# A change to a kernel

A Trainium2 kernel in Tile for eight cores. Each change is traced through the code before it is run; then its result is given, and at the end why.

## The inputs

From the reference program:

~~~python
kernel_name = 'mk_macaron_d1_jaxref_r8_c641a3'
~~~

The reference program's inputs, by name, type and shape, before any split over the cores:

~~~text
L0_attn_x: bfloat16 [4, 1024, 128]
L0_attn_gamma: bfloat16 [128]
L0_attn_w_q: bfloat16 [128, 1024]
L0_attn_w_kv: bfloat16 [128, 2048]
L0_attn_null_kv: bfloat16 [16, 4, 64]
L0_attn_q_scale: bfloat16 [64]
L0_attn_k_scale: bfloat16 [64]
L0_attn_w_out: bfloat16 [1024, 128]
L0_ffn_Wc: bfloat16 [128, 32, 4]
L0_ffn_bc: bfloat16 [32, 4]
L0_ffn_W1: bfloat16 [32, 4, 128, 32]
L0_ffn_b1: bfloat16 [32, 4, 32]
L0_ffn_W2: bfloat16 [32, 4, 128, 32]
L0_ffn_b2: bfloat16 [32, 4, 128]
~~~

## The kernel

This version passes the check below. Lines that stand in the diff are not repeated here, as marked.

~~~python
# ... lines 1 to 4 stand in the diff
from concourse.libnrt import PhysicalAddress
from concourse.kernels.custom_comms.operand import DstId, remote_transfer
from concourse.kernels.custom_comms.subchip_allgather import NODE, plan
from concourse.masks import make_identity
A = mybir.AluOpType
F = mybir.ActivationFunctionType
# ... lines 11 to 20 stand in the diff
        "L0_attn_x": (("core_a", "core_b"), "hbm", None),
        "L0_ffn_W1": (("core_a", "core_b", "hbm"), None, None, None),
        "L0_ffn_W2": (("core_a", "core_b", "hbm"), None, None, None),
# ... lines 24 to 63 stand in the diff
        for arm in tc.SwitchCoreId([mybir.EngineType.Pool], n=NODE):
            me = plan(2, arm.node_id_4 & 1)[arm.pa.phys]
            tr = []
            for par, w in enumerate(me.writes):
                pa = PhysicalAddress.from_phys(w.dst)
                src, dst = sends(me.rank, par)
                tr.append(
                    remote_transfer(
                        dst_ids=[DstId(rid=pa.rid, pnc=pa.pnc)],
                        dma_engine_mask=w.engines,
                        remote_sem=sem.sem,
                        src=src,
                        dst=dst,
                    )
                )
            cc.remote_dma_fused(tr)
# ... lines 80 to 147 stand in the diff
            n2 = cc.remote_dma_broadcast_einops(w2[:], w2t[:], remote_sem=s2, repeat="R p f -> S p R f")
            cc.wait_inc(s1, n1, acquire=[w1[:]])
            cc.wait_inc(s2, n2, acquire=[w2[:]])
        w1f = w1[:].rearrange("p r f -> p (r f)")
# ... lines 152 to 166 stand in the diff
            nc.sync.dma_start(
# ... lines 168 to 240 stand in the diff
            for t in range(4):
                nc.vector.bn_stats(st[:, t, :], x[:, t, :])
                nc.vector.bn_aggr(mv[:, t, :], st[:, t, :])
            r = wrk.tile([128, 4], FP, name=name + "r")
            if twice:
                nc.scalar.activation(r[:], mv[:, :, 1], F.Ln, scale=1.0 + EPS, bias=epst[:, 1:2])
            else:
                nc.scalar.activation(r[:], mv[:, :, 1], F.Ln, bias=epst[:, 0:1])
            nc.scalar.activation(r[:], r[:], F.Exp, scale=-0.5)
            xh = wrk.tile([128, 4, 128], BF, name=name + "xh")
            for t in range(4):
                nc.vector.tensor_scalar(
                    xh[:, t, :], x[:, t, :], mv[:, t, 0:1], r[:, t : t + 1], op0=A.subtract, op1=A.mult
                )
            return xh
        def transpose4(src, bank):
            for t in range(4):
                nc.tensor.transpose(bank[:, t, :], src[:, t, :], ident[:])
        def ffn(x, out, name):
            xh = layernorm(x, name, False)
            pt = bankA([128, 4, 128], BF)
            transpose4(xh, pt)
            xT = wrk.tile([128, 512], BF, name=name + "xT")
            nc.scalar.copy(xT[:], pt[:].rearrange("p t c -> p (t c)"))
            pl = bankA([128, 512])
            nc.tensor.matmul(pl[:], lhsT=wc[:], rhs=xT[:], start=True, stop=True)
            lt = wrk.tile([128, 16, 32], FP, name=name + "lt")
            nc.vector.scalar_tensor_tensor(
                lt[:],
                pl[:].rearrange("p (n t) -> p n t", t=32),
                bcf[:, 0:1],
                tie[:].unsqueeze(1).broadcast_to((128, 16, 32)),
                op0=A.add,
                op1=A.add,
            )
            mx = wrk.tile([128, 16], FP, name=name + "mx")
            nc.vector.tensor_reduce(mx[:], lt[:], axis=AX.X, op=A.max)
            pmT = wrk.tile([128, 4, 128], BF, name=name + "pmT")
            nc.vector.tensor_tensor(
                pmT[:].rearrange("p a (g t) -> p (a g) t", t=32),
                lt[:],
                mx[:].unsqueeze(2).broadcast_to((128, 16, 32)),
                op=A.is_equal,
            )
            pp = bankA([128, 4, 128], BF)
            transpose4(pmT, pp)
            pm = wrk.tile([128, 4, 128], BF, name=name + "pm")
            nc.scalar.copy(pm[:], pp[:])
            pt2 = wrk.tile([128, 128, 16], BF, name=name + "pt2")
            for g in range(4):
                bk = (bankO if g % 2 == 0 else bankP)([128, 4, 128])
                for t in range(4):
                    nc.tensor.matmul(
                        bk[:, t, :],
                        lhsT=xh[32 * g : 32 * g + 32, t, :],
                        rhs=pm[32 * g : 32 * g + 32, t, :],
                        start=True,
                        stop=True,
                        tile_position=(32 * g, 0),
                    )
                eng = nc.vector.tensor_copy if g % 2 == 0 else nc.scalar.copy
                eng(pt2[:, :, 4 * g : 4 * g + 4].rearrange("d e t -> d t e"), bk[:])
            rps = wrk.tile([128, 16, 128], BF, name=name + "rps")
            for q in range(4):
                bk = bankA([128, 8, 4, 16])
                nc.tensor.matmul(
                    bk[:].rearrange("p e s n -> p (e s n)"),
                    lhsT=b1[:],
                    rhs=onehot[:, q * 512 : (q + 1) * 512],
                    start=True,
                    stop=False,
                    skip_group_check=True,
                )
                for e in range(8):
                    ee = 8 * q + e
                    nc.tensor.matmul(
                        bk[:, e].rearrange("p s n -> p (s n)"),
                        lhsT=w1f[:, ee * 128 : (ee + 1) * 128],
                        rhs=pt2[:, 4 * ee : 4 * ee + 4, :].rearrange("p s n -> p (s n)"),
                        start=False,
                        stop=(e == 7),
                        skip_group_check=True,
                    )
                for s in range(4):
                    o = hb[32 * s : 32 * s + 32, 8 * q : 8 * q + 8, s, :]
                    i = bk[32 * s : 32 * s + 32, :, s, :]
                    if s % 2 == 0:
                        nc.vector.tensor_scalar_max(o, i, 0.0)
                    else:
                        nc.scalar.activation(o, i, F.Relu)
                b2k = (bankO if q % 2 == 0 else bankP)([128, 8, 4, 16])
                for e in range(8):
                    ee = 8 * q + e
                    nc.tensor.matmul(
                        b2k[:, e].rearrange("p s n -> p (s n)"),
                        lhsT=w2f[:, ee * 128 : (ee + 1) * 128],
                        rhs=hb[:, ee].rearrange("p s n -> p (s n)"),
                        start=True,
                        stop=True,
                    )
                eng = nc.vector.tensor_copy if q % 2 == 0 else nc.scalar.copy
                eng(
                    rps[:, :, 32 * q : 32 * q + 32].rearrange("d n e -> d e n"),
                    b2k[:].rearrange("p e s n -> p (e s) n"),
                )
            rts = wrk.tile([128, 16, 128], BF, name=name + "rts")
            for h in range(4):
                bk = bankA([128, 4, 128], BF)
                for j in range(4):
                    nc.tensor.transpose(bk[:, j, :], rps[:, 4 * h + j, :], ident[:])
                eng = nc.vector.tensor_copy if h % 2 == 0 else nc.scalar.copy
                eng(rts[:, 4 * h : 4 * h + 4, :], bk[:])
            res = bankP([128, 4, 128])
            for t in range(4):
                nc.tensor.matmul(
                    res[:, t, :], lhsT=pmT[:, t, :], rhs=b2[:], start=(t == 0), stop=False, skip_group_check=True
                )
            for g in range(4):
                for t in range(4):
                    nc.tensor.matmul(
                        res[32 * g : 32 * g + 32, t, :],
                        lhsT=pmT[:, t, 32 * g : 32 * g + 32],
                        rhs=rts[:, 4 * g + t, :],
                        start=False,
                        stop=True,
                        tile_position=(0, 32 * g),
                        skip_group_check=True,
# ... lines 368 to 537 stand in the diff
            nc,
            "x2",
            rec[:],
            lambda me, dst: (part[:, dst].rearrange("p t d -> p (t d)"), rec[:, me].rearrange("p t d -> p (t d)")),
        )
        x2 = wrk.tile([128, 4, 128], FP, name="x2")
# ... lines 544 to 550 stand in the diff
            n = cc.remote_dma_broadcast_einops(
                every[:], x3[:].rearrange("p t d -> p (t d)"), remote_sem=so, repeat="R p f -> S p R f"
            )
            cc.wait_inc(so, n, acquire=[every[:]])
        for b in range(4):
            for h in range(2):
                eng = nc.sync if h == 0 else nc.scalar
                eng.dma_start(
                    out=outs[0][b, h * 512 : (h + 1) * 512].rearrange("(t p) d -> p t d", p=128),
                    in_=every[:, 2 * b + h].rearrange("p (t d) -> p t d", d=128),
                )
~~~

## The check

Each version is built for the chip and then run in the instruction-level simulator with its race detector on. The run must end, and the outputs must be finite and agree with the reference within bounds. A version can fail by a data race, a semaphore race, a deadlock, NaN or inf, wrong values, a read of memory that it has not written, or a refusal by the build. The simulator fills memory that was never written with NaN and refuses most reads of bytes that still belong to an earlier tile. Tile gives a tile its slot at its first write; tiles of one tag take their slots in the order in which the code first writes them, while other ready work may be reordered; a deadlock over slots is found when the kernel is built. The race detector takes semaphore waits and drains, with what follows from them, as order. Queue order serves between TensorE's matmuls and transposes, except in the row-tile case below; on another engine it does not order a compute instruction's write after an earlier compute instruction's read, whatever the distance. It also counts as data races, when nothing orders them, two engines on one PSUM bank and 32-partition quadrant, reads included; two matmuls from different row tiles of one tiling mode into one bank and quadrant; and two Pool instructions in which different Q7 cores both read or both write the same 16 partitions, the cores being counted from each operand's start partition. A wait on an engine's compute instruction covers its earlier compute instructions. Most reads of SBUF or PSUM bytes last written under another tensor's name are refused, padding included.

## Change 1, to the kernel above

~~~diff
--- before.py
+++ after.py
@@ -1,4 +1,5 @@
 import math
+import ml_dtypes
 import numpy as np
 import concourse.bass as bass
 from concourse import mybir
@@ -11,10 +12,12 @@
 AX = mybir.AxisListType
 BF = mybir.dt.bfloat16
 FP = mybir.dt.float32
+NPBF = ml_dtypes.bfloat16
 HEADS, DH, N, D = 16, 64, 1024, 128
 SLOTS, PAIRS = 8, 4
-WID = [64, 128, 256, 512, 512, 512, 512, 512]
+KR = DH + 6
 EPS = 1e-5
+NEG = -30000.0
 GROUPS = [list(range(8))]
 def input_shard_spec():
     return {
@@ -24,40 +27,40 @@
     }
 def _slopes():
     start = 2.0 ** (-(2.0 ** (-(math.log2(HEADS) - 3.0))))
-    return np.array([start * start**i for i in range(HEADS)], dtype=np.float32)
-def _bias_cols():
-    cols, n = {}, 0
-    for s in range(SLOTS):
-        w = WID[s]
-        for c in range(N // w):
-            centre = c * w + w // 2
-            for u in range(8):
-                if 128 * u < (c + 1) * w:
-                    key = (s, centre - 128 * u)
-                    if key not in cols:
-                        cols[key] = n
-                        n += 1
-    return cols, n
+    return np.array([start * start**i for i in range(HEADS)], dtype=np.float32).astype(np.float64)
+def _split3(v):
+    hi = v.astype(NPBF)
+    r = v - hi.astype(np.float64)
+    mid = r.astype(NPBF)
+    lo = (r - mid.astype(np.float64)).astype(NPBF)
+    return np.stack([hi, mid, lo], axis=-1)
+AUG = PAIRS * 8 * 2 * 2 * 6
+C_MASK, C_M16, C_SEL, C_NUL, C_END = AUG, AUG + 128, AUG + 144, AUG + 272, AUG + 278
 def _tables():
     sl = _slopes()
-    cols, n = _bias_cols()
+    tab = np.zeros((2, 128, C_END), NPBF)
     p = np.arange(128)
-    bias = np.zeros((2, 128, n), np.float32)
-    for (s, delta), c in cols.items():
-        for h in range(2):
-            bias[h, :, c] = sl[2 * s + h] * (p - delta)
-    i = np.arange(N)
-    nul = np.zeros((2, 4, PAIRS, N), np.float32)
     for h in range(2):
-        for pr in range(PAIRS):
-            for hl in range(2):
-                s = 2 * pr + hl
-                w = WID[s]
-                q0 = (i // w) * w + w // 2
-                for k in range(2):
-                    nul[h, hl * 2 + k, pr] = sl[2 * s + h] * (k - 2 - q0) / 8.0
+        aug = np.ones((128, PAIRS, 8, 2, 2, 6), NPBF)
+        for s in range(SLOTS):
+            for u in range(8):
+                pos = _split3(sl[2 * s + h] * (128.0 * u + p))
+                aug[:, s // 2, u, 0, s % 2, 3:6] = pos
+                aug[:, s // 2, u, 1, s % 2, 0:3] = -pos
+        tab[h, :, :AUG] = aug.reshape(128, AUG)
+        tab[h, :, C_MASK:C_M16] = np.where(p[:, None] > p[None, :], NEG, 0.0).astype(NPBF)
+        row = np.arange(128)
+        tab[h, :, C_M16:C_SEL] = ((row[:, None] // 2) % 16 == np.arange(16)[None]).astype(NPBF)
+        for k in range(2):
+            for s in range(SLOTS):
+                r = k * 8 + s
+                tab[h, r, C_SEL:C_NUL] = ((row // 32 == s // 2) & (row // 16 % 2 == s % 2) & (row % 2 == k)).astype(NPBF)
+                tab[h, r, C_NUL : C_NUL + 3] = 1.0
+                tab[h, r, C_NUL + 3 : C_END] = _split3(np.array(sl[2 * s + h] * (k - 2.0)))
     tie = np.tile((np.arange(32, dtype=np.float32) * np.float32(1e-6 / 31.0))[None], (128, 1))
-    return bias, nul, tie, cols
+    oh = np.zeros((32, 32, 64), NPBF)
+    oh[np.arange(32), np.arange(32)] = 1.0
+    return tab, tie, oh.reshape(32, 2048)
 def _pair_exchange(tc, nc, name, out, sends):
     with tc.collective(replica_groups=GROUPS, shared_outs=[out], sems=1, stream=name) as cc:
         (sem,) = cc.sems
@@ -80,68 +83,57 @@
         cc.wait_inc(sem, 16, acquire=[out])
 def kernel(tc, ins, outs):
     nc = tc.nc
-    bias_np, nul_np, tie_np, bcols = _tables()
-    nbias = bias_np.shape[2]
-    bias_dr = nc.inline_tensor(bias_np, name="bias_tab")
-    nul_dr = nc.inline_tensor(nul_np, name="nul_tab")
+    tab_np, tie_np, oh_np = _tables()
+    tab_dr = nc.inline_tensor(tab_np, name="const_tab")
     tie_dr = nc.inline_tensor(tie_np, name="tie_tab")
-    oh = np.zeros((32, 32, 64), np.float32)
-    oh[np.arange(32), np.arange(32)] = 1.0
-    oh_dr = nc.inline_tensor(oh.reshape(32, 2048), name="oh_tab")
-    m4 = np.zeros((4, 2), np.float32)
-    m4[0:2, 0] = 1.0
-    m4[2:4, 1] = 1.0
-    m4_dr = nc.inline_tensor(m4, name="m4_tab")
+    oh_dr = nc.inline_tensor(oh_np, name="oh_tab")
     pid = nc.partition_id()
     half = pid % 2
     with (
         tc.sbuf_pool(name="cst", bufs=1) as cst,
         tc.sbuf_pool(name="wrk", bufs=1) as wrk,
         tc.sbuf_pool(name="rot", bufs=2) as rot,
-        tc.psum_pool(name="ps", bufs=1) as ps,
     ):
-        def bankA(shape, dt=FP):
-            return ps.tile(shape, dt, tag="A", name="bA", bufs=4)
-        def bankO(shape, dt=FP):
-            return ps.tile(shape, dt, tag="O", name="bO", bufs=2)
-        def bankP(shape, dt=FP):
-            return ps.tile(shape, dt, tag="P", name="bP", bufs=2)
-        def banksB(k, shape, dt=FP):
-            return [(bankO if i % 2 == 0 else bankP)(shape, dt) for i in range(k)]
         x0 = cst.tile([128, 4, 128], BF, name="x0")
+        w1l = cst.tile([128, 512], BF, name="w1l")
+        w2l = cst.tile([128, 512], BF, name="w2l")
         nc.sync.dma_start(out=x0[:], in_=ins["L0_attn_x"][0].rearrange("(t p) d -> p t d", p=128))
-        w1l = cst.tile([128, 512], BF, name="w1l")
         nc.scalar.dma_start(
+            out=w2l[:].rearrange("p (e f) -> p e f", f=32), in_=ins["L0_ffn_W2"].rearrange("e s d f -> d (e s) f")
+        )
+        nc.sync.dma_start(
             out=w1l[:].rearrange("p (e f) -> p e f", f=32), in_=ins["L0_ffn_W1"].rearrange("e s d f -> d (e s) f")
         )
-        w2l = cst.tile([128, 512], BF, name="w2l")
-        nc.sync.dma_start(
-            out=w2l[:].rearrange("p (e f) -> p e f", f=32), in_=ins["L0_ffn_W2"].rearrange("e s d f -> d (e s) f")
-        )
+        nc.scalar.preload_act_table_set("natural_log_exp_and_others")
+        ident = cst.tile([128, 128], BF, name="ident")
+        make_identity(nc, ident[:])
         wc = cst.tile([128, 128], BF, name="wc")
-        nc.scalar.dma_start(out=wc[:], in_=ins["L0_ffn_Wc"].rearrange("d e s -> d (e s)"))
+        nc.sync.dma_start(out=wc[:], in_=ins["L0_ffn_Wc"].rearrange("d e s -> d (e s)"))
         bcb = cst.tile([128, 1], BF, name="bcb")
         nc.sync.dma_start(out=bcb[:], in_=ins["L0_ffn_bc"].rearrange("e (s o) -> (e s) o", o=1))
         tie = cst.tile([128, 32], FP, name="tie")
-        nc.scalar.dma_start(out=tie[:], in_=tie_dr[:])
+        nc.sync.dma_start(out=tie[:], in_=tie_dr[:])
         b1 = cst.tile([32, 128], BF, name="b1")
         nc.sync.dma_start(out=b1[:], in_=ins["L0_ffn_b1"].rearrange("e s f -> e (s f)"))
         onehot = cst.tile([32, 2048], BF, name="onehot")
-        nc.gpsimd.dma_start(out=onehot[:], in_=oh_dr[:])
+        nc.sync.dma_start(out=onehot[:], in_=oh_dr[:])
         b2 = cst.tile([128, 128], BF, name="b2")
-        nc.scalar.dma_start(out=b2[:], in_=ins["L0_ffn_b2"].rearrange("e s d -> (e s) d"))
-        ident = cst.tile([128, 128], BF, name="ident")
-        make_identity(nc, ident[:])
-        nc.scalar.preload_act_table_set("natural_log_exp_and_others")
+        nc.sync.dma_start(out=b2[:], in_=ins["L0_ffn_b2"].rearrange("e s d -> (e s) d"))
+        epst = cst.tile([128, 2], FP, name="epst")
+        nc.vector.memset(epst[:, 0:1], EPS)
+        nc.vector.memset(epst[:, 1:2], EPS * EPS)
         hb = cst.tile([128, 32, 4, 16], BF, name="hb")
-        nc.gpsimd.memset(hb[:], 0.0)
+        nc.vector.memset(hb[:], 0.0)
+        KA = cst.tile([128, SLOTS, N], BF, name="KA")
+        QA = cst.tile([128, SLOTS, N], BF, name="QA")
         w1 = cst.tile([128, 8, 512], BF, name="w1")
         w2 = cst.tile([128, 8, 512], BF, name="w2")
         w2t = cst.tile([128, 512], BF, name="w2t")
-        pw = bankP([128, 4, 128], BF)
-        for e in range(4):
-            nc.tensor.transpose(pw[:, e, :], w2l[:, e * 128 : (e + 1) * 128], ident[:])
-        nc.vector.tensor_copy(w2t[:], pw[:].rearrange("p e d -> p (e d)"))
+        with tc.psum_pool(name="psw", bufs=1) as psw:
+            pw = psw.tile([128, 4, 128], BF, name="pw")
+            for e in range(4):
+                nc.tensor.transpose(pw[:, e, :], w2l[:, e * 128 : (e + 1) * 128], ident[:])
+            nc.scalar.copy(w2t[:], pw[:].rearrange("p e d -> p (e d)"))
         with tc.collective(replica_groups=GROUPS, shared_outs=[w1[:], w2[:]], sems=2, stream="w") as cc:
             s1, s2 = cc.sems
             n1 = cc.remote_dma_broadcast_einops(w1[:], w1l[:], remote_sem=s1, repeat="R p f -> S p R f")
@@ -152,15 +144,28 @@
         w2f = w2[:].rearrange("p r f -> p (r f)")
         def head_cols(ap2):
             return ap2.rearrange("c (s t d) -> c s t d", t=2, d=DH)[:, :, bass.ds(half, 1), :].rearrange("c s o d -> c s (o d)")
-        wq = cst.tile([128, 512], BF, name="wq")
-        wk = cst.tile([128, 512], BF, name="wk")
+        wkq = cst.tile([128, 2, 512], BF, name="wkq")
         wv = cst.tile([128, 512], BF, name="wv")
         for t, src in (
-            (wq, ins["L0_attn_w_q"][:, :]),
-            (wk, ins["L0_attn_w_kv"][:, 0:1024]),
-            (wv, ins["L0_attn_w_kv"][:, 1024:2048]),
+            (wkq[:, 0], ins["L0_attn_w_kv"][:, 0:1024]),
+            (wkq[:, 1], ins["L0_attn_w_q"][:, :]),
+            (wv[:], ins["L0_attn_w_kv"][:, 1024:2048]),
         ):
-            nc.sync.dma_start(out=t[:].rearrange("c (s d) -> c s d", d=DH), in_=head_cols(src))
+            nc.sync.dma_start(out=t.rearrange("c (s d) -> c s d", d=DH), in_=head_cols(src))
+        gam = cst.tile([128, 1], BF, name="gam")
+        nc.sync.dma_start(out=gam[:], in_=ins["L0_attn_gamma"].rearrange("(d o) -> d o", o=1))
+        tab = cst.tile([128, C_END], BF, name="tab")
+        nc.sync.dma_start(out=tab[:], in_=tab_dr[bass.ds(half, 1)].rearrange("o p c -> (o p) c"))
+        qs = cst.tile([64, 2], BF, name="qs")
+        nc.sync.dma_start(out=qs[:, 0:1], in_=ins["L0_attn_q_scale"].rearrange("(d o) -> d o", o=1))
+        nc.sync.dma_start(out=qs[:, 1:2], in_=ins["L0_attn_k_scale"].rearrange("(d o) -> d o", o=1))
+        nkv = cst.tile([16, 2, DH], BF, name="nkv")
+        nv = ins["L0_attn_null_kv"].rearrange("(s t) (k c) d -> k t s (c d)", t=2, c=2)
+        for k in range(2):
+            nc.sync.dma_start(
+                out=nkv[8 * k : 8 * k + 8].rearrange("s c d -> s (c d)"),
+                in_=nv[k, bass.ds(half, 1)].rearrange("o s f -> (o s) f"),
+            )
         wo = cst.tile([128, PAIRS, 128], BF, name="wo")
         wov = ins["L0_attn_w_out"].rearrange("(p l t d) m -> l t d p m", l=2, t=2, d=DH)
         for l in range(2):
@@ -168,73 +173,62 @@
                 out=wo[64 * l : 64 * l + 64],
                 in_=wov[l, bass.ds(half, 1)].rearrange("o d p m -> (o d) p m"),
             )
-        gam = cst.tile([128, 1], BF, name="gam")
-        nc.sync.dma_start(out=gam[:], in_=ins["L0_attn_gamma"].rearrange("(d o) -> d o", o=1))
-        qs = cst.tile([128, 2], BF, name="qs")
-        for l in range(2):
-            nc.sync.dma_start(out=qs[64 * l : 64 * l + 64, 0:1], in_=ins["L0_attn_q_scale"].rearrange("(d o) -> d o", o=1))
-            nc.sync.dma_start(out=qs[64 * l : 64 * l + 64, 1:2], in_=ins["L0_attn_k_scale"].rearrange("(d o) -> d o", o=1))
-        bias = cst.tile([128, nbias], FP, name="bias")
-        nc.sync.dma_start(out=bias[:], in_=bias_dr[bass.ds(half, 1)].rearrange("o p c -> (o p) c"))
-        nulf = cst.tile([4, PAIRS, N], FP, name="nulf")
-        nc.sync.dma_start(out=nulf[:], in_=nul_dr[bass.ds(half, 1)].rearrange("o r p c -> (o r) p c"))
-        m4t = cst.tile([4, 2], FP, name="m4t")
-        nc.sync.dma_start(out=m4t[:], in_=m4_dr[:])
-        nkv = cst.tile([4, 2, PAIRS, DH], BF, name="nkv")
-        nv = ins["L0_attn_null_kv"].rearrange("(p l t) (n k) d -> l t n k p d", l=2, t=2, k=2)
-        for l in range(2):
-            for k in range(2):
-                nc.sync.dma_start(
-                    out=nkv[2 * l : 2 * l + 2, k],
-                    in_=nv[l, bass.ds(half, 1), :, k].rearrange("o n p d -> (o n) p d"),
-                )
+        def consts():
+            nc.gpsimd.memset(KA[64:128], 0.0)
+            nc.gpsimd.memset(QA[64:128], 0.0)
+            nc.gpsimd.memset(NK[:], 0.0)
+            nc.gpsimd.memset(pn[:], 0.0)
+            nc.gpsimd.tensor_copy(
+                KQB[:, :, :, DH:KR], tab[:, 0:AUG].rearrange("p (a b) -> p a b", b=6).rearrange("p (q a) b -> p q a b", q=PAIRS)
+            )
+            nc.gpsimd.memset(vaug[:, :, :, DH : DH + 1], 1.0)
+            nc.gpsimd.memset(c8[:], 1.0)
+            qsf = cst.tile([64, 2], FP, name="qsf")
+            nc.gpsimd.tensor_copy(qsf[:], qs[:])
+            nc.gpsimd.tensor_tensor(c8[0:64], qsf[:, 0:1], qsf[:, 1:2], op=A.mult)
+            nc.gpsimd.tensor_scalar(c8[0:64], c8[0:64], 8.0, None, op0=A.mult)
+            nsq = cst.tile([16, DH], FP, name="nsq")
+            nc.gpsimd.tensor_tensor(nsq[:], nkv[:, 0], nkv[:, 0], op=A.mult)
+            nss = cst.tile([16, 1], FP, name="nss")
+            nc.vector.tensor_reduce(nss[:], nsq[:], axis=AX.X, op=A.add)
+            nc.vector.tensor_scalar_max(nss[:], nss[:], 1e-24)
+            nc.scalar.activation(nss[:], nss[:], F.Ln)
+            nc.scalar.activation(nss[:], nss[:], F.Exp, scale=-0.5)
+            ntok = cst.tile([16, KR], BF, name="ntok")
+            nc.vector.tensor_scalar(ntok[:, 0:DH], nkv[:, 0], nss[:, 0:1], None, op0=A.mult)
+            nc.vector.tensor_copy(ntok[:, DH:KR], tab[0:16, C_NUL:C_END])
+            nvb = cst.tile([16, DH + 1], BF, name="nvb")
+            nc.gpsimd.memset(nvb[:], 1.0)
+            nc.gpsimd.tensor_copy(nvb[:, 0:DH], nkv[:, 1])
+            bk = bankP([128, 16], BF)
+            nc.tensor.transpose(bk[0:KR, :], ntok[:], ident[0:16, 0:16])
+            nc.vector.tensor_copy(NK[0:KR, :], bk[0:KR, :])
+            bk = bankP([128, DH + 1])
+            nc.tensor.matmul(bk[:], lhsT=tab[0:16, C_SEL:C_NUL], rhs=nvb[:], start=True, stop=True)
+            vb = cst.tile([128, DH + 1], BF, name="vb")
+            nc.vector.tensor_copy(vb[:], bk[:])
+            nc.gpsimd.tensor_tensor(
+                VN[:].rearrange("r l t d -> r (l t) d"),
+                vb[:].unsqueeze(1).broadcast_to((128, 16, DH + 1)),
+                tab[:, C_M16:C_SEL].unsqueeze(2).broadcast_to((128, 16, DH + 1)),
+                op=A.mult,
+            )
+        KQB = cst.tile([128, PAIRS, 32, KR], BF, name="KQB")
+        vaug = cst.tile([128, 8, SLOTS, DH + 1], BF, name="vaug")
+        NK = cst.tile([128, 16], BF, name="NK")
+        VN = cst.tile([128, 2, 8, DH + 1], BF, name="VN")
+        pn = cst.tile([128, PAIRS, 128], BF, name="pn")
+        PNT = cst.tile([128, PAIRS, 128], BF, name="PNT")
+        c8 = cst.tile([128, 1], FP, name="c8")
+        gamf = cst.tile([128, 1], FP, name="gamf")
         bcf = cst.tile([128, 1], FP, name="bcf")
-        nc.gpsimd.tensor_copy(bcf[:], bcb[:])
-        gamf = cst.tile([128, 1], FP, name="gamf")
-        nc.gpsimd.tensor_copy(gamf[:], gam[:])
-        qsf = cst.tile([128, 2], FP, name="qsf")
-        nc.gpsimd.tensor_copy(qsf[:], qs[:])
-        cc_ = cst.tile([128, 1], FP, name="cc_")
-        nc.gpsimd.tensor_tensor(cc_[:], qsf[:, 0:1], qsf[:, 1:2], op=A.mult)
-        c2 = cst.tile([128, 1], FP, name="c2")
-        nc.gpsimd.tensor_tensor(c2[:], cc_[:], cc_[:], op=A.mult)
-        ind = cst.tile([128, 4], BF, name="ind")
-        nc.gpsimd.memset(ind[:], 0.0)
-        nc.gpsimd.memset(ind[0:64, 0:1], 1.0)
-        nc.gpsimd.memset(ind[64:128, 1:2], 1.0)
-        nc.gpsimd.tensor_copy(ind[0:64, 2:3], c2[0:64])
-        nc.gpsimd.tensor_copy(ind[64:128, 3:4], c2[64:128])
-        epst = cst.tile([128, 3], FP, name="epst")
-        nc.gpsimd.memset(epst[:, 0:1], EPS)
-        nc.gpsimd.memset(epst[:, 1:2], EPS * EPS)
-        nc.gpsimd.memset(epst[:, 2:3], math.log(8.0))
-        nulh = cst.tile([4, PAIRS, N], BF, name="nulh")
-        nc.gpsimd.tensor_copy(nulh[:], nulf[:])
-        null = cst.tile([4, PAIRS, N], BF, name="null")
-        nc.gpsimd.tensor_tensor(nulf[:], nulf[:], nulh[:], op=A.subtract)
-        nc.gpsimd.tensor_copy(null[:], nulf[:])
-        nksq = cst.tile([4, PAIRS, DH], FP, name="nksq")
-        nc.gpsimd.tensor_tensor(nksq[:], nkv[:, 0], nkv[:, 0], op=A.mult)
-        nkss = cst.tile([4, PAIRS], FP, name="nkss")
-        nc.vector.tensor_reduce(nkss[:], nksq[:], axis=AX.X, op=A.add)
-        nc.vector.tensor_scalar_max(nkss[:], nkss[:], 1e-24)
-        nc.scalar.activation(nkss[:], nkss[:], F.Ln)
-        nc.scalar.activation(nkss[:], nkss[:], F.Exp, scale=-0.5)
-        nkn = cst.tile([4, PAIRS, DH], FP, name="nkn")
-        nc.gpsimd.tensor_tensor(nkn[:], nkv[:, 0], nkss[:].unsqueeze(2).broadcast_to((4, PAIRS, DH)), op=A.mult)
-        nkb = cst.tile([4, PAIRS, 2, DH], BF, name="nkb")
-        vnb = cst.tile([4, PAIRS, 2, DH + 1], BF, name="vnb")
-        for l in range(2):
-            nc.gpsimd.tensor_scalar(nkb[:, :, l], nkn[:], m4t[:, l : l + 1], None, op0=A.mult)
-            nc.gpsimd.tensor_scalar(vnb[:, :, l, 0:DH], nkv[:, 1], m4t[:, l : l + 1], None, op0=A.mult)
-            nc.gpsimd.tensor_copy(vnb[:, :, l, DH], m4t[:, l : l + 1].broadcast_to((4, PAIRS)))
-        nkT = cst.tile([128, PAIRS, 4], BF, name="nkT")
-        pn = bankP([128, PAIRS, 4], BF)
-        for p in range(PAIRS):
-            nc.tensor.transpose(pn[:, p, :], nkb[:, p].rearrange("r l d -> r (l d)"), ident[0:4, 0:4])
-        nc.vector.tensor_copy(nkT[:], pn[:])
-        vaug = cst.tile([128, 8, SLOTS, DH + 1], BF, name="vaug")
-        nc.gpsimd.memset(vaug[:, :, :, DH : DH + 1], 1.0)
+        nc.vector.tensor_copy(bcf[:], bcb[:])
+        def ffn_banks(ps):
+            return [
+                lambda shape, dt=FP, tag=tag, n=n: ps.tile(shape, dt, tag=tag, name="b" + tag, bufs=n)
+                for tag, n in (("A", 4), ("O", 2), ("P", 2))
+            ]
+        bankA = bankO = bankP = None
         def layernorm(x, name, twice):
             st = wrk.tile([128, 4, nc.vector.BN_STATS_DIM], FP, name=name + "st")
             mv = wrk.tile([128, 4, 2], FP, name=name + "mv")
@@ -368,170 +362,231 @@
                     )
             nc.vector.scalar_tensor_tensor(out[:], res[:], 0.5, x[:], op0=A.mult, op1=A.add)
         x1 = wrk.tile([128, 4, 128], FP, name="x1")
-        ffn(x0, x1, "f1")
-        xn = layernorm(x1, "at", True)
-        pt = bankA([128, 4, 128], BF)
-        transpose4(xn, pt)
-        xTo = wrk.tile([128, 512], BF, name="xTo")
-        nc.vector.tensor_scalar(xTo[:], pt[:].rearrange("p t c -> p (t c)"), gamf[:, 0:1], None, op0=A.mult)
-        XT = wrk.tile([128, 2, 512], BF, name="XT")
-        _pair_exchange(tc, nc, "x1", XT[:], lambda me, dst: (xTo[:], XT[:, me, :]))
-        XTf = XT[:].rearrange("p h c -> p (h c)")
-        KT = wrk.tile([128, PAIRS, N], BF, name="KT")
-        QT = wrk.tile([128, PAIRS, N], BF, name="QT")
-        QR = wrk.tile([128, PAIRS, N], BF, name="QR")
+        with tc.psum_pool(name="psf1", bufs=1) as ps:
+            bankA, bankO, bankP = ffn_banks(ps)
+            ffn(x0, x1, "f1")
+            consts()
+            nc.vector.tensor_copy(gamf[:], gam[:])
+            xn = layernorm(x1, "at", True)
+            pt = bankA([128, 4, 128], BF)
+            transpose4(xn, pt)
+            xTo = wrk.tile([128, 512], BF, name="xTo")
+            nc.vector.tensor_scalar(xTo[:], pt[:].rearrange("p t c -> p (t c)"), gamf[:, 0:1], None, op0=A.mult)
+            XT = wrk.tile([128, 2, 512], BF, name="XT")
+            _pair_exchange(tc, nc, "x1", XT[:], lambda me, dst: (xTo[:], XT[:, me, :]))
+            XTf = XT[:].rearrange("p h c -> p (h c)")
         OT = wrk.tile([128, PAIRS, N], BF, name="OT")
-        rk = wrk.tile([128, PAIRS, 8, 2], FP, name="rk")
-        def prep_v(u):
-            bk = bankP([128, 512])
-            nc.tensor.matmul(bk[:], lhsT=XTf[:, u * 128 : (u + 1) * 128], rhs=wv[:], start=True, stop=True)
-            nc.vector.tensor_copy(vaug[:, u, :, 0:DH], bk[:].rearrange("p (s d) -> p s d", d=DH))
-        def prep_pair(p):
-            sl = slice(p * 128, (p + 1) * 128)
-            sq = rot.tile([128, N], BF, name="sq")
-            sk = rot.tile([128, N], BF, name="sk")
-            for h in range(2):
-                c = slice(h * 512, h * 512 + 512)
-                bk = bankP([128, 512])
-                nc.tensor.matmul(bk[:], lhsT=wk[:, sl], rhs=XTf[:, c], start=True, stop=True)
-                nc.vector.tensor_copy(KT[:, p, c], bk[:])
-                bk = bankP([128, 512])
-                nc.tensor.matmul(bk[:], lhsT=wq[:, sl], rhs=XTf[:, c], start=True, stop=True)
-                nc.vector.tensor_copy(QR[:, p, c], bk[:])
-                nc.gpsimd.tensor_tensor(sk[:, c], KT[:, p, c], KT[:, p, c], op=A.mult)
-                nc.gpsimd.tensor_tensor(sq[:, c], QR[:, p, c], QR[:, p, c], op=A.mult)
-            ss = bankP([128, 8, 4])
-            sskp = bankP([128, 8, 2])
-            for u in range(8):
-                uc = slice(u * 128, (u + 1) * 128)
-                nc.tensor.matmul(sskp[:, u, :], lhsT=sk[:, uc], rhs=ind[:, 0:2], start=True, stop=True)
-                nc.tensor.matmul(ss[:, u, :], lhsT=sq[:, uc], rhs=ind[:], start=True, stop=True)
-            nn = rot.tile([128, 2, 8, 2], FP, name="nn")
-            nc.vector.tensor_scalar_max(nn[:, 0], sskp[:], 1e-24)
-            nc.vector.tensor_scalar_max(nn[:, 1], ss[:, :, 0:2], 1e-24)
-            nc.scalar.activation(nn[:], nn[:], F.Ln)
-            nc.scalar.activation(rk[:, p], nn[:, 0], F.Exp, scale=-0.5, bias=epst[:, 2:3])
-            rq = rot.tile([128, 8, 2], FP, name="rq")
-            nc.scalar.activation(rq[:], nn[:, 1], F.Exp, scale=-0.5)
-            rqh = rot.tile([128, 2, 8, 2], BF, name="rqh")
-            nc.gpsimd.tensor_copy(rqh[:, 0], rq[:])
-            nc.gpsimd.tensor_tensor(rqh[:, 1], rq[:], rqh[:, 0], op=A.subtract)
-            rqb = rot.tile([128, 2, 8, 2, DH], BF, name="rqb")
-            nc.gpsimd.tensor_copy(
-                rqb[:].rearrange("p a u l d -> p (a u l) d"),
-                rqh[:].rearrange("p a u l -> p (a u l)").unsqueeze(2).broadcast_to((128, 32, DH)),
-            )
-            for h in range(2):
-                bk = bankP([128, 512])
-                for t in range(4):
-                    for a in range(2):
+        rl = wrk.tile([128, PAIRS, 2, 2, 4], FP, name="rl")
+        part = wrk.tile([128, 2, 4, 128], BF, name="part")
+        with tc.psum_pool(name="psa", bufs=1) as ps:
+            def bankS():
+                return ps.tile([128, 2, 512], FP, tag="S", name="bS", bufs=2)
+            def bankO(shape, dt=FP):
+                return ps.tile(shape, dt, tag="O", name="bO", bufs=2)
+            def bankP(shape, dt=FP):
+                return ps.tile(shape, dt, tag="P", name="bP", bufs=2)
+            def prep_v(u):
+                bk = bankO([128, 512]) if u < 4 else bankP([128, 512])
+                nc.tensor.matmul(bk[:], lhsT=XTf[:, u * 128 : (u + 1) * 128], rhs=wv[:], start=True, stop=True)
+                eng = nc.scalar.copy if u < 4 else nc.vector.tensor_copy
+                eng(vaug[:, u, :, 0:DH], bk[:].rearrange("p (s d) -> p s d", d=DH))
+            def prep_a(p, uu, early=False):
+                bk = bankP([128, 8, DH])
+                for i in range(2):
+                    u = 2 * uu + i
+                    nc.tensor.matmul(
+                        bk[:, 4 * i : 4 * i + 4, :].rearrange("p a d -> p (a d)"),
+                        lhsT=XTf[:, u * 128 : (u + 1) * 128],
+                        rhs=wkq[:, :, p * 128 : (p + 1) * 128],
+                        start=True,
+                        stop=True,
+                    )
+                sq = rot.tile([128, 8, DH], FP, name="sq")
+                nc.scalar.activation(sq[:], bk[:], F.Square)
+                ss = rot.tile([128, 8], FP, name="ss")
+                nc.vector.tensor_reduce(ss[:], sq[:], axis=AX.X, op=A.add)
+                nc.vector.tensor_scalar_max(ss[:], ss[:], 1e-24)
+                rr = rot.tile([128, 8], FP, name="rr")
+                nc.scalar.activation(rr[:], ss[:], F.Ln)
+                nc.scalar.activation(rr[:], rr[:], F.Exp, scale=-0.5)
+                nc.vector.tensor_tensor(
+                    KQB[:, p, 8 * uu : 8 * uu + 8, 0:DH], bk[:], rr[:].unsqueeze(2).broadcast_to((128, 8, DH)), op=A.mult
+                )
+            def prep_b(p, uu, early=False):
+                bk = bankP([128, 2, 2, 2, 128], BF)
+                for kq in range(2):
+                    for l in range(2):
+                        for i in range(2):
+                            nc.tensor.transpose(
+                                bk[0:KR, kq, l, i, :], KQB[:, p, 8 * uu + 4 * i + 2 * kq + l, :], ident[:]
+                            )
+                c = slice(uu * 256, uu * 256 + 256)
+                nc.vector.tensor_copy(
+                    KA[0:KR, 2 * p : 2 * p + 2, c], bk[0:KR, 0].rearrange("r l i c -> r l (i c)")
+                )
+                nc.vector.tensor_scalar(
+                    QA[0:KR, 2 * p : 2 * p + 2, c],
+                    bk[0:KR, 1].rearrange("r l i c -> r l (i c)"),
+                    c8[0:KR, 0:1],
+                    None,
+                    op0=A.mult,
+                )
+            def null_keys(p, qb):
+                bk = bankP([128, 2, 4, 2])
+                for l in range(2):
+                    s = 2 * p + l
+                    for t in range(4):
+                        c = qb * 512 + t * 128
                         nc.tensor.matmul(
-                            bk[:, t * 128 : (t + 1) * 128],
-                            lhsT=rqb[:, a, 4 * h + t].rearrange("p l d -> p (l d)"),
-                            rhs=ident[:],
-                            start=(a == 0),
-                            stop=(a == 1),
+                            bk[:, l, t, :], lhsT=QA[:, s, c : c + 128], rhs=NK[:, s :: 8], start=True, stop=True
                         )
-                c = slice(h * 512, h * 512 + 512)
-                nc.vector.scalar_tensor_tensor(QT[:, p, c], QR[:, p, c], cc_[:, 0:1], bk[:], op0=A.mult, op1=A.mult)
-        def attend(p, qb):
-            q0 = qb * 512
-            sn = bankA([4, 512])
-            nc.tensor.matmul(sn[:], lhsT=nkT[:, p, :], rhs=QT[:, p, q0 : q0 + 512], start=True, stop=False)
-            nc.tensor.matmul(sn[:], lhsT=ident[0:4, 0:4], rhs=nulh[:, p, q0 : q0 + 512], start=False, stop=False)
-            nc.tensor.matmul(sn[:], lhsT=ident[0:4, 0:4], rhs=null[:, p, q0 : q0 + 512], start=False, stop=True)
-            pnl = rot.tile([4, 512], BF, name="pnl")
-            nc.scalar.activation(pnl[:], sn[:], F.Exp, scale=8.0)
-            O = [bankO([128, 4, DH + 1]) for _ in range(2)]
-            for l in range(2):
-                for t in range(4):
-                    nc.tensor.matmul(
-                        O[l][:, t, :],
-                        lhsT=pnl[:, t * 128 : (t + 1) * 128],
-                        rhs=vnb[:, p, l, :],
-                        start=(t == 0),
-                        stop=False,
-                        skip_group_check=True,
-                    )
-            nu = 4 * (qb + 1)
-            for u in range(nu):
+                nc.scalar.activation(
+                    pn[:, p, 32 * p : 32 * p + 32].rearrange("q (l t k) -> q l t k", l=2, k=2)[:, :, 4 * qb : 4 * qb + 4, :],
+                    bk[:],
+                    F.Exp,
+                )
+                bt = bankP([128, 128], BF)
+                nc.tensor.transpose(bt[:], pn[:, p, :], ident[:])
+                nc.vector.tensor_copy(PNT[:, p, :], bt[:])
+            steps = [(p, qb, u) for p in range(PAIRS) for qb in range(2) for u in range(4 * qb + 3, -1, -1)]
+            live = {}
+            def emit_s(i):
+                p, qb, u = steps[i]
+                q0 = qb * 512
                 c0 = max(0, 128 * u - q0)
                 w = 512 - c0
-                S = [bankA([128, 512]) for _ in range(2)]
-                for l in range(2):
-                    r = slice(64 * l, 64 * l + 64)
-                    nc.tensor.matmul(
-                        S[l][:, 0:w],
-                        lhsT=KT[r, p, u * 128 : (u + 1) * 128],
-                        rhs=QT[r, p, q0 + c0 : q0 + 512],
-                        start=True,
-                        stop=True,
-                        tile_position=(64 * l, 0),
-                    )
+                diag = 128 * u >= q0
+                S = bankS()
                 for l in range(2):
                     s = 2 * p + l
-                    P = rot.tile([128, 512], BF, name="P", bufs=6)
-                    a = c0
-                    while a < 512:
-                        b = min(512, (a // WID[s] + 1) * WID[s])
-                        ch = (q0 + a) // WID[s]
-                        col = bcols[(s, ch * WID[s] + WID[s] // 2 - 128 * u)]
-                        nc.scalar.activation(
-                            P[:, a - c0 : b - c0],
-                            S[l][:, a - c0 : b - c0],
-                            F.Exp,
-                            scale=rk[:, p, u, l : l + 1],
-                            bias=bias[:, col : col + 1],
+                    m = diag and p == 0
+                    nc.tensor.matmul(
+                        S[:, l, 0:w],
+                        lhsT=KA[:, s, u * 128 : (u + 1) * 128],
+                        rhs=QA[:, s, q0 + c0 : q0 + 512],
+                        start=True,
+                        stop=not m,
+                        skip_group_check=True,
+                    )
+                    if m:
+                        nc.tensor.matmul(
+                            S[:, l, 0:128],
+                            lhsT=ident[:],
+                            rhs=tab[:, C_MASK:C_M16],
+                            start=False,
+                            stop=True,
+                            skip_group_check=True,
                         )
-                        a = b
-                    if 128 * u >= q0:
-                        nc.gpsimd.affine_select(
-                            P[:, 0:128],
-                            P[:, 0:128],
-                            pattern=[[1, 128]],
-                            compare_op=A.is_ge,
-                            fill=0.0,
-                            base=0,
-                            channel_multiplier=-1,
+                P = rot.tile([128, 2, 512], BF, name="P", bufs=4)
+                nc.scalar.activation(P[:, :, 0:w], S[:, :, 0:w], F.Exp)
+                if diag and p > 0:
+                    nc.gpsimd.affine_select(
+                        P[:, :, 0:128],
+                        P[:, :, 0:128],
+                        pattern=[[0, 2], [1, 128]],
+                        compare_op=A.is_ge,
+                        fill=0.0,
+                        base=0,
+                        channel_multiplier=-1,
+                    )
+                live[i] = (P, c0)
+            def emit_pv(i):
+                p, qb, u = steps[i]
+                P, c0 = live.pop(i)
+                if u == 4 * qb + 3:
+                    O = [bankO([128, 4, DH + 1]) for _ in range(2)]
+                    live["O"] = O
+                    for l in range(2):
+                        nc.tensor.matmul(
+                            O[l][:].rearrange("q t d -> q (t d)"),
+                            lhsT=PNT[:, p, :],
+                            rhs=VN[:, l, 4 * qb : 4 * qb + 4, :].rearrange("r t d -> r (t d)"),
+                            start=True,
+                            stop=False,
+                            skip_group_check=True,
                         )
+                O = live["O"]
+                for l in range(2):
                     for t in range(c0 // 128, 4):
                         nc.tensor.matmul(
                             O[l][:, t, :],
-                            lhsT=P[:, t * 128 - c0 : t * 128 - c0 + 128],
-                            rhs=vaug[:, u, s, :],
+                            lhsT=P[:, l, t * 128 - c0 : t * 128 - c0 + 128],
+                            rhs=vaug[:, u, 2 * p + l, :],
                             start=False,
-                            stop=(u == 4 * qb + t),
+                            stop=(u == 0),
                             skip_group_check=True,
                         )
-            On = rot.tile([128, 4, 2, DH], BF, name="On")
-            for l in range(2):
-                rl = rot.tile([128, 4], FP, name="rl")
-                nc.vector.reciprocal(rl[:], O[l][:, :, DH])
-                nc.vector.tensor_tensor(
-                    On[:, :, l, :], O[l][:, :, 0:DH], rl[:].unsqueeze(2).broadcast_to((128, 4, DH)), op=A.mult
-                )
-            bk = bankP([128, 4, 128], BF)
-            for t in range(4):
-                nc.tensor.transpose(bk[:, t, :], On[:, t].rearrange("p l d -> p (l d)"), ident[:])
-            nc.vector.tensor_copy(OT[:, p, q0 : q0 + 512], bk[:].rearrange("p t c -> p (t c)"))
-        prep_pair(0)
-        for u in range(8):
-            prep_v(u)
-        for p in range(PAIRS):
-            attend(p, 0)
-            if p + 1 < PAIRS:
-                prep_pair(p + 1)
-            attend(p, 1)
-        part = wrk.tile([128, 2, 4, 128], BF, name="part")
-        for qb in range(2):
-            bk = bankP([128, 4, 128])
-            for t in range(4):
-                for p in range(PAIRS):
-                    c = qb * 512 + t * 128
-                    nc.tensor.matmul(
-                        bk[:, t, :], lhsT=OT[:, p, c : c + 128], rhs=wo[:, p, :], start=(p == 0), stop=(p == PAIRS - 1)
-                    )
-            nc.vector.tensor_copy(part[:, qb], bk[:])
+            def normalise(p, qb):
+                O = live["O"]
+                On = rot.tile([128, 4, 2, DH], BF, name="On")
+                for l in range(2):
+                    nc.vector.reciprocal(rl[:, p, qb, l], O[l][:, :, DH])
+                    nc.vector.tensor_tensor(
+                        On[:, :, l, :],
+                        O[l][:, :, 0:DH],
+                        rl[:, p, qb, l].unsqueeze(2).broadcast_to((128, 4, DH)),
+                        op=A.mult,
+                    )
+                return On
+            def to_ot(p, qb, On):
+                bk = bankP([128, 4, 128], BF)
+                for t in range(4):
+                    nc.tensor.transpose(bk[:, t, :], On[:, t].rearrange("p l d -> p (l d)"), ident[:])
+                nc.vector.tensor_copy(OT[:, p, qb * 512 : qb * 512 + 512], bk[:].rearrange("p t c -> p (t c)"))
+            extra = {}
+            def at(i, f, *a):
+                extra.setdefault(i, []).append((f, a))
+            base = {}
+            for i, (p, qb, u) in enumerate(steps):
+                base.setdefault((p, qb), i)
+            at(0, prep_a, 0, 2)
+            at(0, prep_a, 0, 3)
+            at(1, prep_b, 0, 2)
+            at(1, prep_b, 0, 3)
+            for u in range(4, 8):
+                at(u - 4, prep_v, u)
+            at(3, null_keys, 0, 1)
+            for p in range(PAIRS):
+                b = base[(p, 1)]
+                if p + 1 < PAIRS:
+                    f = base[(p, 0)]
+                    span = [f + 1, f + 3, f + 5, f + 7] if p else [f + 3, f + 5, f + 6, f + 7]
+                    for uu in range(4):
+                        at(span[uu], prep_a, p + 1, uu)
+                        at(span[uu] + 2, prep_b, p + 1, uu)
+                    at(base[(p + 1, 0)] - 2, null_keys, p + 1, 0)
+                    at(base[(p + 1, 1)] - 2, null_keys, p + 1, 1)
+            for u in range(2):
+                prep_a(0, u, True)
+            for u in range(2):
+                prep_b(0, u, True)
+            for u in range(4):
+                prep_v(u)
+            null_keys(0, 0)
+            emit_s(0)
+            emit_s(1)
+            pend = []
+            for i, (p, qb, u) in enumerate(steps):
+                emit_pv(i)
+                if u == 0:
+                    pend.append((i, p, qb, normalise(p, qb)))
+                if i + 2 < len(steps):
+                    emit_s(i + 2)
+                for f, a in extra.get(i, []):
+                    f(*a)
+                if pend and pend[0][0] < i:
+                    to_ot(*pend.pop(0)[1:])
+            for e in pend:
+                to_ot(*e[1:])
+            for qb in range(2):
+                bk = bankP([128, 4, 128])
+                for t in range(4):
+                    for p in range(PAIRS):
+                        c = qb * 512 + t * 128
+                        nc.tensor.matmul(
+                            bk[:, t, :], lhsT=OT[:, p, c : c + 128], rhs=wo[:, p, :], start=(p == 0), stop=(p == PAIRS - 1)
+                        )
+                nc.vector.tensor_copy(part[:, qb], bk[:])
         rec = wrk.tile([128, 2, 4, 128], BF, name="rec")
         _pair_exchange(
             tc,
@@ -544,7 +599,9 @@
         nc.vector.tensor_tensor(x2[:], rec[:, 0], rec[:, 1], op=A.add)
         nc.vector.tensor_tensor(x2[:], x2[:], x1[:], op=A.add)
         x3 = wrk.tile([128, 4, 128], BF, name="x3")
-        ffn(x2, x3, "f2")
+        with tc.psum_pool(name="psf2", bufs=1) as ps:
+            bankA, bankO, bankP = ffn_banks(ps)
+            ffn(x2, x3, "f2")
         every = wrk.tile([128, 8, 512], BF, name="every")
         with tc.collective(replica_groups=GROUPS, shared_outs=[every[:]], sems=1, stream="o") as cc:
             (so,) = cc.sems
~~~

### Trace

1. Hunks in the diff's order.
   - Header: `ml_dtypes`, `NPBF`, `KR = 70`, `NEG`; `WID` goes.
   - Tables: `_split3`, a packed bf16 `tab` (2, 128, C_END), bf16 one-hot; bias and null tables go.
   - Prologue: one kernel-wide PSUM pool becomes `psw`, `psf1`, `psa`, `psf2`. DMA queues move. New `KA`, `QA`, packed `wkq`, `nkv` [16,2,64].
   - `consts()`: fills pads, `KQB` columns 64:70, `NK`, `VN`, `c8`, run after the first ffn.
   - Attention: `prep_a`, `prep_b`, `null_keys`, `emit_s`, `emit_pv`, `normalise`, `to_ot` on tags S, O, P, with an `extra` schedule.
   - Tail: second ffn in its own pool. Semaphores and collectives keep their lines.

2. Table offsets. AUG = 4·8·2·2·6 = 768; mask 768:896, M16 896:912, SEL 912:1040, NUL 1040:1046, so C_END = 1046. In `_split3` a 0-d input stacks to shape (3,), matching `C_NUL + 3 : C_END`. The DMAs of `tab` and `onehot` carry bf16 to bf16, so no cast is asked of the sync queue, which the Trainium skill's DMA page reserves to GpSimd. Closed.

3. Names before use. `consts` names `NK`, `KQB`, `VN`, `c8`, `bankP`, some bound below its `def`. It is called inside `psf1`, after those tiles and after `bankA, bankO, bankP = ffn_banks(ps)`. The later `def bankO`/`def bankP` rebind the same kernel scope, and `psf2` rebinds all three before the second ffn. The lambdas hold `ps` as a parameter of `ffn_banks`. Closed.

4. PSUM space. `psf1` and `psf2`: 4+2+2 = 8 banks. `psa`: S is [128,2,512] fp32, 4 KiB or two banks, twice = 4; O 2; P 2; total 8. Each `S[:, l, 0:w]` stays in one bank. `prep_b`'s tile is 2·2·2·128 bf16 = 2048 bytes; `prep_a`'s 512 fp32. `psw` closes before the others open. All fit.

5. SBUF. Main new tiles per partition: KA 16384, QA 16384, KQB 17920, VN 2080, pn and PNT 1024 each, tab 2092. Removed: KT, QT, QR 24576, nulf 16384, nulh and null 16384, bias and rotating rqb tiles. Old and new nearly cancel; rough total about 180 KiB, not close to 208 KiB.

6. Uninitialised reads. `lhsT=KA[:, s, ...]` reads 128 partitions while `prep_b` writes only `0:KR`. Who wrote 70:128? `nc.gpsimd.memset(KA[64:128], 0.0)`, likewise QA; rows 64:70 are then overwritten, a dependency Tile tracks. `NK[:]` and `pn[:]` are fully zeroed first. The transposes read `KQB[..., 0:70]`: 0:64 from `prep_a`, 64:70 from `consts`. `vaug` column 64 is set to one. Closed.

7. Pool cores. Does an offset operand shift the cores? The memsets at partition 64 are the only Pool accesses of KA and QA. `c8` is touched as full, then 0:64, both from partition 0; everything else on Pool starts at 0.

8. Position columns. `KQB` index 8uu+4i+2kq+l equals 4u+2kq+l with u = 2uu+i, the flattening of `aug`. Key columns are [1,1,1,pos], query columns [-pos,1,1,1]; the product is slope·(key − query). `c8` is 1 on rows 64:70 and 8·qscale·kscale on 0:64, so the positions pass unscaled. The split in three bf16 parts keeps precision. Matches softmax up to a per-query constant of the old code.

9. Null keys. `nkv` partition is 8k+s, the row order of SEL and NUL; `NK[:, s::8]` gives columns s and s+8, k = 0 and 1. `pn` column 32p+16l+2t+k agrees with `row // 32 == s // 2`, `row // 16 % 2 == s % 2`, `row % 2 == k`. M16 selects 8l+t, the `VN` axis. With qb = 0, later t columns of `pn` are zero from the memset. Closed.

10. Masks. For p = 0, `ident` times the mask adds NEG where key > query, after a start=True in the same bank, so it accumulates. Pair 0 at slope 0.707 would on the same count reach about 98 and overflow, and it has the matmul mask. No inf appears; the diagonal and null terms keep the denominator positive.

11. Schedule, first trips: before the loop, `prep_a`/`prep_b` 0 and 1, `prep_v` 0–3, `null_keys(0,0)`. i=0 emits S(2), then `prep_a` 2,3 and `prep_v(4)`; i=1 S(3), then `prep_b` 2,3. i=2 emits S(4), (p,qb,u) = (0,1,7), needing KA columns 896:1024: written at i=1. `null_keys(0,1)` at 3 precedes pv(4); `prep_v(7)` at 3 too. Middle: pair 1's `prep_b` at 5,7,8,9; S(12) at i=10; `null_keys(1,0)` at 10 before pv(12); `null_keys(1,1)` at 14 before pv(16). Last pair: preps from f=24 at 27..33, S(36) at 34; steps end at 47 with `to_ot` in the trailing loop.

12. Slots. O takes two tiles per (p,qb); `normalise` reads both before the next group's first write. `P` in `rot` has 4 slots with at most three live. S, P-bank and `On` users finish on code earlier than the next need. Each holder's last use precedes, in code, the first write that needs its slot, so no slot cycle arises.

13. PSUM conflicts. `prep_a`'s `bk` is read by ScalarE Square and VectorE multiply. Could they meet? The multiply needs `rr`, which needs `ss`, which needs `sq`, so the chain orders them. The two-bank Exp read is allowed by the Trainium skill's advanced-details page. O's first matmul sets all 260 columns with start, later ones add; each O owns its bank.

14. Operand legality. VectorE multiplies take one PSUM input each; GpSimd touches only SBUF. Transposes write bf16 with even runs of 128 or 16. `rhs=wkq[:, :, ...]` is [128,2,128] against a flat 256-column output: same count, regular steps; whether the builder insists on equal dims is not printed. Square writes fp32, and the reductions are fp32. Only that builder acceptance, with the stepped slice `s::8`, remains open, with no sign against it.

15. Weighing. No fault was met. The riskiest new access is the full 128-partition read of KA and QA, closed by `nc.gpsimd.memset(KA[64:128], 0.0)` and its QA twin; residual risk lies in builder acceptance of the new operand forms. The forecast is a pass.

Verdict before the run: it passes the check (chance of passing: 83 in 100).

### Result

The version passed the check.

## Why change 1 passed

A near version read memory that it had not written, or went out of bounds:

~~~text
concourse.bass_interp.WorkerFailure: Worker process crashed during simulation: 1 (exit code 1), 2 (exit code 1), 3 (exit code 1), 4 (exit code 1), 5 (exit code 1), 6 (exit code 1), 7 (exit code 1), 8 (exit code 1)
Worker 1 raised RuntimeError: Attempt to read data for sbuf tensor KA_139 (id: 18) accessed memory that's partially uninitialized
(The other workers' errors are in this exception's `raised`, and on stderr.)
~~~

From that version to this one:

~~~diff
--- before.py
+++ after.py
@@ -541,15 +541,15 @@
                 base.setdefault((p, qb), i)
             at(0, prep_a, 0, 2)
+            at(0, prep_a, 0, 3)
             at(1, prep_b, 0, 2)
-            at(1, prep_a, 0, 3)
-            at(2, prep_b, 0, 3)
+            at(1, prep_b, 0, 3)
             for u in range(4, 8):
-                at(u - 3, prep_v, u)
+                at(u - 4, prep_v, u)
             at(3, null_keys, 0, 1)
             for p in range(PAIRS):
                 b = base[(p, 1)]
                 if p + 1 < PAIRS:
-                    f = base[(p, 0)] + (3 if p == 0 else 0)
-                    span = [f + 1, f + 3, f + 5, f + 7] if p else [f + 1, f + 3, f + 4, f + 6]
+                    f = base[(p, 0)]
+                    span = [f + 1, f + 3, f + 5, f + 7] if p else [f + 3, f + 5, f + 6, f + 7]
                     for uu in range(4):
                         at(span[uu], prep_a, p + 1, uu)
~~~

The easiest place to break is the order in which pair 0's second query block meets its keys. Iteration i runs `emit_pv(i)`, then `emit_s(i + 2)`, and only then the calls filed under `extra.get(i, [])`. `steps[4]` is (0, 1, 7), so `emit_s(4)` runs at i = 2 and reads `KA[:, s, u * 128 : (u + 1) * 128]`, columns 896:1024. Only `prep_b(0, 3)` writes rows 0:70 there, over columns 768:1024. In the passing version `at(1, prep_b, 0, 3)` places it one iteration earlier, with its source `at(0, prep_a, 0, 3)` before that.

The near version has `at(2, prep_b, 0, 3)`: at i = 2 the read comes first in the code. Rows 64:128 hold zeros from `nc.gpsimd.memset(KA[64:128], 0.0)` and rows 0:64 hold nothing, which fits "partially uninitialized" on KA. The message does not name the instruction, but only `emit_s` reads `KA`, and in the near version `emit_s(4)` is the only call of it that the code issues before the columns it reads are written. The rule, unwritten bytes refused, comes from the check. Tile tracks only accesses already traced, so it cannot order a read after a write that the code issues later.

The near version also had `at(u - 3, prep_v, u)`: `prep_v(7)` at i = 4, after `emit_pv(4)` reads `vaug` for u = 7 (not run that far). `at(u - 4, prep_v, u)` moves it to i = 3.

The trace in hindsight. The forecast was right. Step 11 decided it: it ran the loop by hand and placed the `KA` columns 896:1024 "written at i=1" ahead of S(4) at i = 2, and "`prep_v(7)` at 3 too" ahead of `emit_pv(4)`. Those are the two places where the near version's schedule differs fatally. Step 15 instead ranked the zeroed pad rows of step 6 as the riskiest access; the pads are sound, but the near run shows that the columns were the tighter spot.

In step 11, "at 27..33" holds for the last pair's `prep_b` calls, while its `prep_a` calls run at 25 to 31.

The pass settles step 14's doubt, the builder's acceptance of `wkq[:, :, ...]` against a flat output and of the slice `s::8`. It does not settle chip behaviour.

To carry over. When producers are hand-scheduled into a software-pipelined loop, list for each early-issued consumer the iteration and the position inside it, and check that every slice it reads has its write earlier in the code, not merely in the same iteration.
